# A change to a kernel

A Trainium2 kernel in raw Bass. Each change is traced through the code before it is run; then its result is given, and at the end why.

## The inputs

The reference program's inputs, by name, type and shape:

~~~text
x: float32 [4, 512, 128]
ctx_1024: float32 [4, 154, 128]
L0_attn_w_attn: float32 [128, 384]
L0_attn_w_proj: float32 [128, 128]
L0_xattn_Wq: float32 [128, 128]
L0_xattn_bq: float32 [128]
L0_xattn_Wk: float32 [128, 128]
L0_xattn_bk: float32 [128]
L0_xattn_Wv: float32 [128, 128]
L0_xattn_bv: float32 [128]
L0_xattn_Wo: float32 [128, 128]
L0_xattn_bo: float32 [128]
L0_ffn_weights: float32 [128, 128]
L0_ffn_scale: float32 [128]
L0_ffn_bias: float32 [128]
L1_attn_w_qkv: float32 [128, 384]
L1_attn_b_qkv: float32 [384]
L1_attn_w_out: float32 [128, 128]
L1_attn_b_out: float32 [128]
L1_xattn_w_q: float32 [128, 128]
L1_xattn_b_q: float32 [128]
L1_xattn_w_k: float32 [128, 128]
L1_xattn_b_k: float32 [128]
L1_xattn_w_v: float32 [128, 128]
L1_xattn_b_v: float32 [128]
L1_xattn_w_o: float32 [128, 128]
L1_xattn_b_o: float32 [128]
L1_ffn_w_freq_real: float32 [128, 128]
L1_ffn_w_freq_imag: float32 [128, 128]
L1_ffn_bias: float32 [128]
~~~

## The kernel

This version passes the check below. Parts that the changes do not touch are left out, as marked.

~~~python
from contextlib import ExitStack
import numpy as np
import concourse.bass as bass
from concourse import mybir
F32 = mybir.dt.float32
F32R = mybir.dt.float32r
ACT = mybir.ActivationFunctionType
ALU = mybir.AluOpType
AX = mybir.AxisListType
P = 128
B, T, D = 4, 512, 128
S = 154
H, DH = 16, 8
G, J = 4, 4
TT = T // P
SPLIT = 32
ROWS = 3 * SPLIT
VW = 32
HALF = VW // 2
GROUPS = (0, 2, 1, 3)
TAIL = 32
TAIL_AT = S - TAIL
NS = 2
PAIRS = B // NS
SCALE = float(DH) ** -0.5
EPS_LN = 1e-5
EPS_DEN = 1e-6
MAX_VAL = 100.0
LIN, X0, FFN0, SELF, X1, FFN1 = range(6)
ATTN = (LIN, X0, SELF, X1)
def constants():
    r = np.arange(P)
    k = 2 * np.pi * ((r[:, None] * r[None, :]) % D) / D
    parts = {
        "ident": np.eye(P),
        "cos": np.cos(k),
# ... lines 37 to 45 left out
    n = 0
    for name, a in parts.items():
        at[name] = (n, n + a.shape[1])
        n += a.shape[1]
        out.append(a.astype(np.float32))
    return at, np.ascontiguousarray(np.concatenate(out, axis=1))
CONST_AT, CONST = constants()
def attention_steps(s, layer):
    shifts, scores, values = [], [], []
    for place, g in enumerate(GROUPS):
        if layer == LIN:
            scores += [("lin_scores", s, layer, g, p) for p in range(2)]
            values += [("lin_values", s, layer, g, p) for p in range(2)]
            continue
        shifts += [("max", s, layer, g, qt, j) for qt in range(TT) for j in range(J if layer == SELF else 2)]
        shifts += [("split", s, layer, g), ("shift", s, layer, g)]
        if layer == SELF:
            scores += [("scores", s, layer, g, kt, half) for kt in range(TT) for half in range(2)]
            values += [("values", s, layer, g, kt) for kt in range(TT)]
        else:
            scores += [("xscores", s, layer, g, part) for part in range(3)]
            values += [("xvalues", s, layer, g)]
    return shifts, scores, values
def unit_of(step):
    kind, s, layer, g = step[:4]
    return {"scores": ("values", s, layer, g, step[4]), "xscores": ("xvalues", s, layer, g),
            "lin_scores": ("lin_values", s, layer, g, step[4])}[kind]
def needs(step):
    kind, s = step[:2]
    if kind == "load":
        return []
    layer = step[2] if kind != "store" else FFN1
    q, k, v = [(n, s, layer) for n in (("q", "kx", "vx") if layer in (X0, X1) else ("q", "k", "v"))]
    if kind == "xt":
        return [("load", s) if layer == LIN else ("ln", s, layer - 1)]
    if kind in ("q", "k", "kx", "v", "vx", "ktok"):
        return [("xt", s, layer)]
    if kind == "state":
        return [v, q, ("ktok", s, layer)] + ([("state", s, layer, step[3] - 1)] if step[3] else [])
    if kind in ("max", "lin_scores"):
        return [q, k]
    if kind == "split":
        g = step[3]
        place = GROUPS.index(g)
        return [("max", s, layer, g, TT - 1, J - 1 if layer == SELF else 1)] + \
               ([("shift", s, layer, GROUPS[place - 2])] if place >= 2 else [])
    if kind == "shift":
        return [("split", s, layer, step[3])]
    if kind in ("scores", "xscores"):
        return [("shift", s, layer, step[3]), k]
    if kind == "values":
        return [("scores", *step[1:], 1), v]
    if kind == "xvalues":
        return [("xscores", *step[1:], 2), v]
    if kind == "lin_values":
        return [("lin_scores", *step[1:]), ("state", s, layer, TT - 2)]
    if kind == "norm":
        return [("xvalues", s, layer, GROUPS[-1]) if layer in (X0, X1) else
                ("values", s, layer, GROUPS[-1], TT - 1) if layer == SELF else ("lin_values", s, layer, GROUPS[-1], 1)]
    if kind == "turn":
        return [("norm", s, layer, n) for n in range(TT // 2)]
    if kind == "y":
        return [("xt" if layer in (FFN0, FFN1) else "turn", s, layer)]
    if kind in ("ln", "store"):
        return [("y" if kind == "ln" else "ln", s, layer)]
    raise ValueError(kind)
def stages(step):
    kind = step[0]
    lin = len(step) > 2 and step[2] == LIN
    if kind == "load":
        return [("queue", 2.5)], 0
    if kind == "store":
        return [("queue", 2.0)], 0
    if kind in ("xt", "turn"):
        return [("pe", .9), ("act", .5)], 1
    if kind == "q":
        return ([("pe", .9), ("dve", .6), ("act", .5), ("dve", .6), ("act", .5), ("dve", .4), ("dma", 5.)], 3) if lin \
            else ([("pe", .9), ("act", .5), ("dve", .6), ("dma", 5.)], 2)
    if kind == "k":
        return ([("pe", .9), ("dve", .6), ("act", .5), ("dve", .6), ("act", .5), ("dve", .4), ("dma", 9.)], 3) if lin \
            else ([("pe", .9), ("act", .5), ("dve", .6), ("dma", 9.)], 2)
    if kind == "kx":
        return [("pe", .3), ("act", .3), ("dve", .3), ("dma", 8.), ("pool", 1.)], 2
    if kind == "ktok":
        return [("pe", .9), ("dve", .6), ("act", .5), ("dve", .6)], 3
    if kind == "v":
        return [("pe", .9), ("dve", .9)], 1
    if kind == "vx":
        return [("pe", .7), ("dve", 1.5)], 1
    if kind == "state":
        return [("pe", .9), ("dve", .65)], 1
    if kind == "max":
        return [("pe", .22 if step[2] == SELF else .14), ("dve", .58 if step[2] == SELF else .4)], 1
    if kind == "split":
        return [("dve", .5)], 0
    if kind == "shift":
        return [("pe", .28), ("act", .4)], 1
    if kind in ("scores", "xscores"):
        return ([("pe", .22), ("act", .5)], 1) if kind == "xscores" and step[4] == 2 else \
               ([("pe", .44), ("act", .93)], 1)
    if kind == "lin_scores":
        return [("pe", .6), ("dve", 1.2)], 1
    if kind in ("values", "xvalues", "lin_values"):
        return ([("pe", .9), ("act", .5)] if ("heads_out", step) in signals(step) else [("pe", .9)]), 0
    if kind == "norm":
        return [("pe", .9), ("dve", 1.1)], 1
    if kind == "y":
        return [("pe", .9), ("dve", 2.), ("pool", .4)], 1
    if kind == "ln":
        return [("dve", .6)], 0
    raise ValueError(kind)
def plan():
    every = {}
    sequences = []
    scores, values = [], []
    for s in range(NS):
        chain = [("load", s)]
        for layer in ATTN:
            names = {LIN: ("xt", "q", "k", "v", "ktok"), SELF: ("xt", "k", "q", "v")}.get(layer, ("xt", "kx", "q", "vx"))
            chain += [(n, s, layer) for n in names]
            if layer == LIN:
                chain += [("state", s, layer, c) for c in range(TT - 1)]
            chain += [("norm", s, layer, n) for n in range(TT // 2)] + \
                     [("turn", s, layer), ("y", s, layer), ("ln", s, layer)]
            if layer in (X0, X1):
                chain += [("xt", s, layer + 1), ("y", s, layer + 1), ("ln", s, layer + 1)]
        chain.append(("store", s))
        sequences.append(chain)
    for layer in ATTN:
        for s in range(NS):
            m, sc, va = attention_steps(s, layer)
            sequences.append(m)
            scores += sc
            values += va
    sequences += [scores, values]
    every = [x for seq in sequences for x in seq]
    last_scores = {unit_of(x): x for x in scores}
    users = {x: [] for x in every}
    for x in every:
        for y in needs(x):
            users[y].append(x)
    for seq in (scores, values):
        for a, b in zip(seq, seq[1:]):
            users[a].append(b)
    way = {}
    def length(x):
        if x not in way:
            way[x] = sum(t for _, t in stages(x)[0]) + max((length(u) for u in users[x]), default=0.0)
        return way[x]
    free = dict.fromkeys(("pe", "act", "dve", "pool", "dma", "queue"), 0.0)
    banks = {"misc": [0.0], "score": [0.0, 0.0], "max": [0.0, 0.0], "heads": [0.0]}
    end, units_done = {}, 0
    out = []
    def bank_of(step):
        kind = step[0]
        if kind in ("scores", "xscores", "lin_scores"):
            return "score"
        return "max" if kind == "max" else "misc" if kind in MISC_KINDS else None
    def times(step):
        parts, frees = stages(step)
        t = max((end[x] for x in needs(step)), default=0.0) + LAG
        bank = bank_of(step)
        if bank:
            t = max(t, banks[bank][0] + LAG)
        if step in HEADS_START:
            t = max(t, banks["heads"][0] + LAG)
        begun, begin, stall = [], None, 0.0
        now = dict(free)
        for n, (eng, dur) in enumerate(parts):
            start = max(t, now[eng])
            if n == 0:
                begin = start
            if eng in ("pe", "act", "dve"):
                stall += STALL[eng] * max(0.0, start - max(now[eng], free["pe"] - SLACK))
            t = start + dur
            now[eng] = t
            begun.append(t)
            t += LAG
        return begin, stall, begun, now, frees
    heads = [list(seq) for seq in sequences]
    while any(heads):
        best = None
        for n, seq in enumerate(heads):
            if not seq:
                continue
            x = seq[0]
            if any(y not in end for y in needs(x)):
                continue
            if x[0] in ("scores", "xscores", "lin_scores") and values.index(unit_of(x)) >= units_done + 2:
                continue
            if out and STATE_OPEN(out) and bank_of(x) == "misc" and x[0:3] != STATE_OPEN(out):
                continue
            begin, stall, begun, now, frees = times(x)
            key = begin + stall - WAY * length(x)
            if best is None or key < best[0]:
                best = (key, n, x, begun, now, frees)
        assert best, [h[0] for h in heads if h]
        _, n, x, begun, now, frees = best
        heads[n].pop(0)
        free.update(now)
        end[x] = begun[-1]
        bank = bank_of(x)
        if bank:
            banks[bank] = banks[bank][1:] + [begun[frees]]
        if x[0] in VALUES_KINDS:
            units_done += 1
            if ("heads_out", x) in signals(x):
                banks["heads"] = [begun[-1]]
        out.append(x)
    return out, max(end.values())
MISC_KINDS = ("xt", "q", "k", "kx", "v", "vx", "ktok", "state", "shift", "norm", "turn", "y")
VALUES_KINDS = ("values", "lin_values", "xvalues")
HEADS_START = {x for s in range(NS) for layer in ATTN for x in attention_steps(s, layer)[2]
               if x[3] < G // 2 and (len(x) == 4 or x[4] == 0)}
def STATE_OPEN(out):
    for x in reversed(out):
        if x[0] in MISC_KINDS:
            return x[0:3] if x[0] == "state" and x[3] < TT - 2 else None
    return None
LAG = .2
WAY = .05
STALL = {"pe": 0., "act": .2, "dve": .2}
SLACK = 1.0
BIAS_AFTER = {LIN: X0, FFN0: SELF, SELF: X1, X1: FFN1}
def signals(step):
    kind, rest = step[0], step[1:]
    s = rest[0]
    if kind in ("xt", "v", "turn", "norm", "state", "vx"):
        return [("misc_full", step), ("misc_free", step)]
    if kind in ("q", "k", "ktok"):
        out = [("misc_full", step), ("misc_free", step)]
        if rest[1] == LIN:
            out += [("clipped", step), ("exped", step)]
        if kind != "ktok":
            out += [("hi", step)]
            if rest[1] == LIN:
                out += [("lo", step)]
        return out
    if kind == "kx":
        return [("misc_full", step), ("misc_free", step), ("hi", step), ("tail", step)]
    if kind == "max":
        return [("max_full", step), ("max_free", step)]
    if kind == "split":
        return [("shift_split", step)]
    if kind == "shift":
        return [("misc_full", step), ("misc_free", step)]
    if kind in ("scores", "xscores"):
        return [("scores_full", step), ("probs", step)]
    if kind == "lin_scores":
        return [("scores_full", step), ("masked", step)]
    if kind in ("values", "lin_values", "xvalues"):
        out = [("values_done", step)]
        if rest[2] >= G // 2 and (kind == "xvalues" or rest[3] == (TT if kind == "values" else 2) - 1):
            out.append(("heads_out", step))
        return out
    if kind == "y":
        return [("misc_full", step), ("misc_free", step), (f"var{s}", step), (f"rstd{s}", step)]
    if kind == "ln":
        out = [(f"x{s}", step)]
        if rest[1] in BIAS_AFTER:
            out.append((f"xb{s}", step))
        return out
    return []
STEPS, _ = plan()
def count():
    value, total = {}, {}
    for step in STEPS:
        for name, key in signals(step):
            total[name] = total.get(name, 0) + 1
            value[name, key] = total[name]
    return value, total
VALUE, TOTAL = count()
def ring(kinds, size):
    place, last, n, held = {}, {}, 0, [None] * size
    for step in STEPS:
        if step[0] in kinds:
            place[step] = n % size
            last[step] = held[n % size]
            held[n % size] = step
            n += 1
    return place, last, held
SCORE_PLACE, SCORE_LAST, SCORE_HELD = ring(("scores", "xscores", "lin_scores"), 2)
MAX_PLACE, MAX_LAST, MAX_HELD = ring(("max",), 2)
MISC = [x for x in STEPS if any(name == "misc_full" for name, _ in signals(x))]
MISC_LAST = {b: a for a, b in zip(MISC, MISC[1:])}
UNITS = [x for x in STEPS if x[0] in VALUES_KINDS]
UNIT_AT = {x: n for n, x in enumerate(UNITS)}
HEADS_OUT = [x for x in UNITS if ("heads_out", x) in signals(x)]
HEADS_LAST = {b: a for a, b in zip(HEADS_OUT, HEADS_OUT[1:])}
PRIMED = ("misc_free", "probs", "masked", "max_free", "heads_out", "x0", "x1")
K_STEPS = [[x for x in STEPS if x[0] in ("k", "kx") and x[1] == s] for s in range(NS)]
K_LAST = {b: a for steps in K_STEPS for a, b in zip(steps, steps[1:])}
def bank_end(unit):
    kind, s, layer, g = unit[:4]
    return next(x for x in HEADS_OUT if x[:3] == (kind, s, layer) and x[3] % 2 == g % 2)
def chain_length():
    n = 0
    for step in STEPS:
        if step[0] == "split":
            n += 1
        if step[0] == "norm":
            n += 2 if step[2] == LIN else 1
        if step[0] == "y":
            n += 4 if step[2] == FFN0 else 2
    return n
DVE_CHAIN = chain_length()
def build(nc, x, ctxT, w_lin, w_lin_proj, wx0, bx0, bx0_row, w_ffn0, ffn0_row, w_self, b_self, b_self_row, w_self_out,
          wx1, bx1, bx1_row, w_freq, ffn1_row, const, out):
    with ExitStack() as ctx:
        def sb(name, shape, dt=F32):
            return ctx.enter_context(nc.sbuf_tensor(name, shape, dt))
        def sem(name):
            return ctx.enter_context(nc.semaphore(name))
        C = sb("C", [P, CONST.shape[1]])
        table = {name: C[:, a:b] for name, (a, b) in CONST_AT.items()}
        ident = table["ident"]
        WL = sb("WL", [P, 3 * D])
        WLP = sb("WLP", [P, D])
        WX = [sb(f"WX{i}", [P, 4, D]) for i in range(2)]
        BX = [sb(f"BX{i}", [P, 2]) for i in range(2)]
        BXR = [sb(f"BXR{i}", [P, 2, D]) for i in range(2)]
        WS = sb("WS", [P, 3 * D])
        BS = sb("BS", [P, 2])
        BSR = sb("BSR", [P, 2, D])
        WSO = sb("WSO", [P, D])
        WF0 = sb("WF0", [P, D])
        F0R = sb("F0R", [P, 2, D])
        WFR = sb("WFR", [P, 2, D])
        F1R = sb("F1R", [P, D])
        WF1 = sb("WF1", [P, D])
        GT = sb("GT", [P, 2, D])
        identr = sb("identr", [P, P], F32R)
        zeros = sb("zeros", [P, T])
        halves = sb("halves", [P, TT])
        def each(name, shape, dt=F32):
            return [sb(f"{name}{s}", shape, dt) for s in range(NS)]
        X = each("X", [P, TT, D])
        XB = each("XB", [P, TT, D])
        XT = each("XT", [P, T])
        CT = each("CT", [P, S])
        SM = each("SM", [P, TT - 1, H * VW])
        QS = each("QS", [P, G, T], F32R)
        KM = each("KM", [P, G, J, T], F32R)
        KT = each("KT", [P, G, J * TAIL], F32R)
        VA = each("VA", [P, TT, H * VW])
        VT = each("VT", [P, G, J * VW])
        OT = each("OT", [P, G // 2, T])
        OC = each("OC", [P, T])
        NEG = each("NEG", [P, G, TT, J])
        NMP = [[sb(f"NMP{s}{i}", [P, TT, P], F32R) for i in range(2)] for s in range(NS)]
        O = each("O", [P, TT, D])
        Z = each("Z", [P, TT, D])
        ST6 = each("ST6", [P, TT, 6])
        MV = each("MV", [P, TT, 2])
        VE = each("VE", [P, TT])
        RST = each("RST", [P, TT])
        REC = each("REC", [P, 2 * H])
        QF = [OC[s][:, :] for s in range(NS)]
        KF = [OT[s][:, 0, :] for s in range(NS)]
        KTOK = [OT[s][:, 1, :].rearrange("p (t d) -> p t d", t=TT) for s in range(NS)]
        T1 = [XB[s][:, :, :].rearrange("p t d -> p (t d)") for s in range(NS)]
        T2 = [SM[s][:, TT - 2, :] for s in range(NS)]
        HI = [SM[s][:, 0, :].bitcast(F32R) for s in range(NS)]
        LO = [SM[s][:, 1, :].bitcast(F32R) for s in range(NS)]
        KHI = [Z[s][:, :, :].rearrange("p t d -> p (t d)").bitcast(F32R) for s in range(NS)]
        KLO = [O[s][:, :, :].rearrange("p t d -> p (t d)").bitcast(F32R) for s in range(NS)]
        MARK = sb("MARK", [P, 1])
        PR = sb("PR", [P, 2, J, T])
        PT = sb("PT", [P, 2, T])
        BVM = sb("BVM", [P, 2, D])
        SC = [ctx.enter_context(nc.psum_tensor(f"SC{i}", [P, 2, T], F32)) for i in range(2)]
        MX = [ctx.enter_context(nc.psum_tensor(f"MX{i}", [P, T], F32)) for i in range(2)]
        OTP = ctx.enter_context(nc.psum_tensor("OTP", [P, T], F32))
        MISCP = ctx.enter_context(nc.psum_tensor("MISCP", [P, T], F32))
        QD = [nc.dram_tensor(f"QD{s}", (2, P, T), F32, kind="Internal").ap() for s in range(NS)]
        KD = [nc.dram_tensor(f"KD{s}", (2, P, T), F32, kind="Internal").ap() for s in range(NS)]
        sems = {name: sem(name) for name in TOTAL}
        weights_in = sem("weights_in")
        prep_gpsimd = sem("prep_gpsimd")
        prep_vector = sem("prep_vector")
        prep_tensor = sem("prep_tensor")
        x_in = [sem(f"x_in{s}") for s in range(NS)]
# ... lines 428 to 434 left out
        def done(eng, it, name, key):
            eng.wait_ge(sems[name], it * TOTAL[name] + VALUE[name, key] + (name in PRIMED))
        def earlier(eng, it, name):
            assert name in PRIMED
            eng.wait_ge(sems[name], it * TOTAL[name] + 1)
        def misc_empty(eng, it, step):
            if step in MISC_LAST:
                done(eng, it, "misc_free", MISC_LAST[step])
            else:
                earlier(eng, it, "misc_free")
        def score_empty(eng, it, step):
            last = SCORE_LAST[step]
            if last is None:
                earlier(eng, it, "probs")
                earlier(eng, it, "masked")
            else:
                done(eng, it, "masked" if last[0] == "lin_scores" else "probs", last)
        def heads_out_free(eng, it, unit):
            end = bank_end(unit)
            if end in HEADS_LAST:
                done(eng, it, "heads_out", HEADS_LAST[end])
            else:
                earlier(eng, it, "heads_out")
        def v_columns(tile, at, n):
            first = tile[:, at:at + 1]
            return bass.AP(tensor=tile.tensor, offset=first.offset,
                           ap=[list(tile.ap[0]), [H // 2 * VW + HALF, 2], [VW, H // 2], [1, n]])
        def x_key(s, layer):
            return ("ln", s, layer - 1)
        def w_q(layer):
            return {LIN: WL[:, 0:D], SELF: WS[:, 0:D], X0: WX[0][:, 0, :], X1: WX[1][:, 0, :]}[layer]
        def w_k(layer):
            return {LIN: WL[:, D:2 * D], SELF: WS[:, D:2 * D], X0: WX[0][:, 1, :], X1: WX[1][:, 1, :]}[layer]
        def w_v(layer):
            return {LIN: WL[:, 2 * D:], SELF: WS[:, 2 * D:], X0: WX[0][:, 2, :], X1: WX[1][:, 2, :]}[layer]
        def w_out(layer):
            return {LIN: WLP[:, :], SELF: WSO[:, :], X0: WX[0][:, 3, :], X1: WX[1][:, 3, :],
                    FFN0: WF0[:, :], FFN1: WF1[:, :]}[layer]
        def qk_bias(layer, which):
            return {SELF: BS, X0: BX[0], X1: BX[1]}[layer][:, which:which + 1]
        def v_bias(layer):
            return {SELF: BSR, X0: BXR[0], X1: BXR[1]}[layer][:, 0, :]
        def out_bias(layer):
            return {SELF: BSR[:, 1, :], X0: BXR[0][:, 1, :], X1: BXR[1][:, 1, :], FFN1: F1R[:, :]}[layer]
        def spread(row, n):
            return bass.AP(tensor=row.tensor, offset=row.offset, ap=[list(row.ap[0]), [0, n], list(row.ap[-1])])
        LOADS = {}
        loads_total = {}
        for step in STEPS:
            if step[0] in ("q", "k", "kx"):
                name = ("q" if step[0] == "q" else "k", step[1])
                loads_total[name] = loads_total.get(name, 0) + 1
                LOADS[step] = loads_total[name]
        def landed(eng, it, step):
            name = ("q" if step[0] == "q" else "k", step[1])
            s = step[1]
            eng.wait_ge(q_in[s] if step[0] == "q" else k_in[s],
                        (it * loads_total[name] + LOADS[step]) * 16 * (3 if step[0] == "q" else 3 * J))
        NW = 17
        N_GPREP = 2 + NS * 5 + 1
        N_VPREP = 5 + 2 + J * (1 + 3 * NS)
        block = ctx.enter_context(nc.Block())
        @block.sync
        def _(sp):
# ... lines 499 to 502 left out
                             (WS[:, :], w_self), (BS[:, :], b_self), (BSR[:, :, :], row(b_self_row)),
                             (WSO[:, :], w_self_out), (WF0[:, :], w_ffn0), (F0R[:, :, :], row(ffn0_row)),
                             (WFR[:, :, :], w_freq), (F1R[:, :], row(ffn1_row))):
                sp.dma_start(dst, src).then_inc(weights_in, 16)
            sp.wait_ge(prep_vector, N_VPREP)
            for s in range(NS):
                for g in range(G):
                    sp.dma_start(KM[s][ROWS:P, g, :, :].bitcast(F32), PR[ROWS:P, 0, :, :]).then_inc(aug_in, 16)
            sp.wait_ge(prep_gpsimd, N_GPREP)
            with sp.Fori(0, PAIRS) as it:
                for step in STEPS:
                    kind, s = step[0], step[1]
                    if kind in ("q", "k", "kx"):
                        done(sp, it, "lo" if step[2] == LIN else "misc_free", step)
                        n = S if kind == "kx" else T
                        hi, lo = (HI[s], LO[s]) if kind == "q" else (KHI[s], KLO[s])
                        name, out_sem, in_sem, dram = ("q", q_out[s], q_in[s], QD[s]) if kind == "q" else \
                                                      ("k", k_out[s], k_in[s], KD[s])
                        sp.dma_start(dram[0, :, 0:n], hi[:, 0:n].bitcast(F32)).then_inc(out_sem, 16)
                        sp.dma_start(dram[1, :, 0:n], lo[:, 0:n].bitcast(F32)).then_inc(out_sem, 16)
                        sp.wait_ge(out_sem, (it * loads_total[name, s] + LOADS[step]) * 32)
                        if kind == "q":
                            for blk, part in enumerate((0, 0, 1)):
                                r = slice(SPLIT * blk, SPLIT * blk + SPLIT)
                                sp.dma_start(QS[s][r, :, :].bitcast(F32),
                                             dram[part].rearrange("(g r) t -> r g t", g=G)).then_inc(in_sem, 16)
                            continue
                        for j in range(J):
                            for blk, part in enumerate((0, 1, 0)):
                                r = SPLIT * blk + DH * j
                                src = dram[part].rearrange("(g j d) t -> j d g t", g=G, j=J)[j, :, :, 0:n]
                                sp.dma_start(KM[s][r:r + DH, :, j, 0:n].bitcast(F32), src).then_inc(in_sem, 16)
        @block.gpsimd
        def _(pool):
# ... lines 537 to 552 left out
            with pool.Fori(0, PAIRS) as it:
                for step in STEPS:
                    kind, s = step[0], step[1]
                    if kind == "kx":
                        landed(pool, it, step)
                        nc.gpsimd.tensor_tensor(KT[s][0:ROWS, :, :].rearrange("p g (j n) -> p (g j) n", j=J),
# ... lines 559 to 574 left out
        def _(act):
# ... lines 576 to 580 left out
            with act.Fori(0, PAIRS) as it:
                for step in STEPS:
                    kind, s = step[0], step[1]
                    if kind == "load":
                        earlier(act, it, f"x{s}")
                        act.wait_ge(stored[s], it * 16 + 1)
# ... lines 587 to 590 left out
                    if kind == "store":
                        done(act, it, f"x{s}", ("ln", s, FFN1))
                        act.dma_start(out[bass.ds(it * NS + s, 1), :, :].rearrange("b (t p) d -> p (b t) d", p=P),
                                     X[s][:, :, :]).then_inc(stored[s], 16)
                    if kind == "xt":
                        done(act, it, "misc_full", step)
                        nc.scalar.activation(XT[s][:, :], MISCP[:, :], ACT.Copy).then_inc(sems["misc_free"], 1)
                    if kind == "turn":
                        done(act, it, "misc_full", step)
                        nc.scalar.activation(OC[s][:, :], MISCP[:, :], ACT.Copy).then_inc(sems["misc_free"], 1)
                    if kind in ("q", "k", "ktok") and step[2] == LIN:
                        done(act, it, "clipped", step)
                        nc.scalar.activation(T2[s], T1[s], ACT.Exp).then_inc(sems["exped"], 1)
                        if kind != "ktok":
                            done(act, it, "misc_free", step)
                            nc.scalar.activation((HI if kind == "q" else KHI)[s][:, :],
                                                 (QF if kind == "q" else KF)[s], ACT.Copy)\
                              .then_inc(sems["hi"], 1)
                    elif kind in ("q", "k", "kx"):
                        n = S if kind == "kx" else T
                        done(act, it, "misc_full", step)
                        if step in K_LAST:
                            landed(act, it, K_LAST[step])
                        nc.scalar.activation((HI if kind == "q" else KHI)[s][:, 0:n], MISCP[:, 0:n], ACT.Identity,
                                             bias=qk_bias(step[2], 0 if kind == "q" else 1)).then_inc(sems["hi"], 1)
                    if kind == "shift":
                        done(act, it, "misc_full", step)
                        nc.scalar.activation(QS[s][ROWS:P, step[3], :], MISCP[ROWS:P, :], ACT.Copy)\
                          .then_inc(sems["misc_free"], 1)
                    if kind == "scores":
                        _, _, layer, g, kt, half = step
                        place = SCORE_PLACE[step]
                        unit = UNIT_AT[("values", s, layer, g, kt)]
                        done(act, it, "scores_full", step)
                        if unit >= 2:
                            done(act, it, "values_done", UNITS[unit - 2])
                        nc.scalar.activation(PR[:, unit % 2, 2 * half:2 * half + 2, :], SC[place][:, :, :], ACT.Exp,
                                             scale=SCALE).then_inc(sems["probs"], 1)
                    if kind == "xscores":
                        _, _, layer, g, part = step
                        place = SCORE_PLACE[step]
                        unit = UNIT_AT[("xvalues", s, layer, g)]
                        done(act, it, "scores_full", step)
                        if unit >= 2:
                            done(act, it, "values_done", UNITS[unit - 2])
                        if part < 2:
                            nc.scalar.activation(PR[:, unit % 2, 2 * part:2 * part + 2, :], SC[place][:, :, :],
                                                 ACT.Exp, scale=SCALE).then_inc(sems["probs"], 1)
                        else:
# ... lines 640 to 647 left out
        def _(dve):
# ... lines 649 to 681 left out
            with dve.Fori(0, PAIRS) as it:
                chain = [0]
                CH = DVE_CHAIN
                def link(ins):
                    chain[0] += 1
                    ins.then_inc(dve_self, 1)
                    dve.wait_ge(dve_self, it * CH + chain[0])
                for step in STEPS:
                    kind, s = step[0], step[1]
                    if kind in ("q", "k", "ktok") and step[2] == LIN:
                        done(dve, it, "misc_full", step)
                        nc.vector.tensor_scalar(T1[s], MISCP[:, :], 0.0, None, ALU.min).then_inc(sems["clipped"], 1)
                        done(dve, it, "exped", step)
                        dst = {"q": QF[s], "k": KF[s], "ktok": OT[s][:, 1, :]}[kind]
                        nc.vector.scalar_tensor_tensor(dst, MISCP[:, :], 0.0, T2[s], ALU.max, ALU.add)\
                          .then_inc(sems["misc_free"], 1)
                        if kind != "ktok":
                            done(dve, it, "hi", step)
                            done(dve, it, "misc_free", step)
                            nc.vector.tensor_tensor((LO if kind == "q" else KLO)[s][:, :], dst,
                                                    (HI if kind == "q" else KHI)[s][:, :].bitcast(F32), ALU.subtract)\
                              .then_inc(sems["lo"], 1)
                    elif kind in ("q", "k", "kx"):
                        n = S if kind == "kx" else T
                        hi, lo = (HI[s], LO[s]) if kind == "q" else (KHI[s], KLO[s])
                        done(dve, it, "hi", step)
                        nc.vector.scalar_tensor_tensor(lo[:, 0:n], MISCP[:, 0:n],
                                                       qk_bias(step[2], 0 if kind == "q" else 1),
                                                       hi[:, 0:n].bitcast(F32), ALU.add, ALU.subtract)\
                          .then_inc(sems["misc_free"], 1)
                    if kind == "v":
                        done(dve, it, "misc_full", step)
                        for tt in range(TT):
                            dst = v_columns(VA[s][:, tt, :], 0, DH)
                            src = MISCP[:, tt * D:tt * D + D].rearrange("p (u h c) -> p u h c", u=2, c=DH)
                            if step[2] == LIN:
                                ins = nc.vector.tensor_copy(dst, src)
                            else:
                                vb = v_bias(step[2]).rearrange("p (u h c) -> p u h c", u=2, c=DH)
                                ins = nc.vector.tensor_tensor(dst, src, vb, ALU.add)
                        ins.then_inc(sems["misc_free"], 1)
                    if kind == "vx":
                        i = 0 if step[2] == X0 else 1
                        done(dve, it, "misc_full", step)
                        vb = v_bias(step[2]).rearrange("p (u h c) -> p u h c", u=2, c=DH)
# ... lines 727 to 739 left out
                        ins.then_inc(sems["misc_free"], 1)
                    if kind == "state":
                        done(dve, it, "misc_full", step)
                        if step[3] == 0:
                            landed(dve, it, ("q", s, LIN))
                        nc.vector.tensor_tensor(SM[s][:, step[3], :], MISCP[:, :], table["blockdiag"], ALU.mult)\
                          .then_inc(sems["misc_free"], 1)
                    if kind == "lin_scores":
                        _, _, layer, g, p = step
                        place = SCORE_PLACE[step]
# ... lines 750 to 759 left out
                    if kind == "max":
                        _, _, layer, g, qt, j = step
                        done(dve, it, "max_full", step)
                        place = MAX_PLACE[step]
                        if layer == SELF:
                            src, dst = MX[place][:, :], NEG[s][:, g, qt, j:j + 1]
                        else:
# ... lines 767 to 769 left out
                    if kind == "split":
                        _, _, layer, g = step
                        place = GROUPS.index(g)
                        done(dve, it, "max_free", [x for x in STEPS if x[0:4] == ("max", s, layer, g)][-1])
                        if place >= 2:
                            done(dve, it, "misc_free", ("shift", s, layer, GROUPS[place - 2]))
                        nmp = NMP[s][place % 2]
                        hi = nmp[:, :, ROWS:ROWS + J]
                        link(nc.vector.tensor_copy(hi, NEG[s][:, g, :, :]))
                        nc.vector.tensor_tensor(nmp[:, :, ROWS + J:ROWS + 2 * J], NEG[s][:, g, :, :],
                                                hi.bitcast(F32), ALU.subtract).then_inc(sems["shift_split"], 1)
                    if kind == "norm":
                        _, _, layer, n = step
                        done(dve, it, "misc_full", step)
                        m = MISCP[:, :].rearrange("p (t b u c) -> p t b u c", t=2, u=2, c=HALF)
                        den = MISCP[:, :].rearrange("p (b c) -> p b c", c=HALF)[:, :, DH]
                        if layer == LIN:
                            link(nc.vector.tensor_scalar(REC[s][:, :], den, EPS_DEN, None, ALU.add))
                            den = REC[s][:, :]
# ... lines 789 to 796 left out
                        ins.then_inc(sems["misc_free"], 1)
                    if kind == "y":
# ... lines 799 to 805 left out
                            ins.then_inc(sems["misc_free"], 1)
# ... lines 807 to 809 left out
                        else:
                            res = X[s] if layer == LIN else XB[s]
                            if layer != LIN:
                                done(dve, it, f"xb{s}", ("ln", s, layer - 1))
                            nc.vector.tensor_tensor(z, y, res[:, :, :], ALU.add).then_inc(sems["misc_free"], 1)
# ... lines 815 to 824 left out
                    if kind == "ln":
# ... lines 826 to 829 left out
                        ins.then_inc(sems[f"x{s}"], 1)
                assert chain[0] == CH, chain[0]
        @block.tensor
        def _(pe):
# ... lines 834 to 846 left out
            with pe.Fori(0, PAIRS) as it:
                for step in STEPS:
                    kind, s = step[0], step[1]
                    if kind == "xt":
                        if step[2] == LIN:
                            pe.wait_ge(x_in[s], it * 32 + 32)
                        else:
# ... lines 854 to 858 left out
                    if kind in ("q", "k"):
                        misc_empty(pe, it, step)
                        mm(MISCP[:, :], (w_q if kind == "q" else w_k)(step[2]), XT[s][:, :], start=True, stop=True)\
                            .then_inc(sems["misc_full"], 1)
                    if kind == "kx":
                        misc_empty(pe, it, step)
                        pe.wait_ge(x_in[s], it * 32 + 32)
                        mm(MISCP[:, 0:S], w_k(step[2]), CT[s][:, :], start=True, stop=True)\
                            .then_inc(sems["misc_full"], 1)
                    if kind == "vx":
                        misc_empty(pe, it, step)
                        mm(MISCP[:, 0:D], CT[s][:, 0:P], w_v(step[2]), start=True, stop=True)
# ... lines 871 to 873 left out
                        ins.then_inc(sems["misc_full"], 1)
                    if kind in ("v", "ktok"):
                        misc_empty(pe, it, step)
                        w = w_v(step[2]) if kind == "v" else w_k(step[2])
# ... lines 878 to 880 left out
                    if kind == "state":
                        c = step[3]
                        misc_empty(pe, it, step)
                        mm(MISCP[:, :], KTOK[s][:, c, :], VA[s][:, c, :], start=(c == 0), stop=True,
                           skip_group_check=True).then_inc(sems["misc_full"], 1)
                    if kind == "lin_scores":
                        _, _, layer, g, p = step
                        if p == 0:
# ... lines 889 to 899 left out
                    if kind == "lin_values":
                        _, _, layer, g, p = step
                        unit = UNIT_AT[step]
                        done(pe, it, "masked", ("lin_scores", s, layer, g, p))
                        if p == 0:
                            if g < G // 2:
# ... lines 906 to 908 left out
                        for c in range(2):
# ... lines 910 to 914 left out
                            for j in range(J):
                                h = g * J + j
                                ins = mm(OTP[VW * j:VW * j + VW, t], VA[s][:, n, h * VW:h * VW + VW],
                                         PR[:, unit % 2, c, j * P:j * P + P], start=(n == 0 and g < G // 2), stop=True,
                                         skip_group_check=True)
                        ins.then_inc(sems["values_done"], 1)
                    if kind == "max":
                        _, _, layer, g, qt, j = step
                        if qt == 0 and j == 0:
                            if g == 0:
                                landed(pe, it, ("q", s, layer))
# ... lines 926 to 1023 left out
def kernel(**inputs):
# ... lines 1025 to 1053 left out
    args = [nc.dram_tensor(k, v.shape, _mybir.dt.from_np(v.dtype), kind="ExternalInput").ap()
            for k, v in arrays.items()]
    args.append(nc.dram_tensor("out_0_dram", (B, T, D), _mybir.dt.from_np(_np.dtype("float32")),
# ... lines 1057 to 1061 left out
~~~

## The check

Each version is built for the chip and then run in the instruction-level simulator with its race detector on. The run must end, and the outputs must be finite and agree with the reference within bounds. A version can fail by a data race, a semaphore race, a deadlock, NaN or inf, wrong values, a read of memory that it has not written, or a refusal by the build. The simulator fills memory that was never written with NaN and refuses most reads of bytes that still belong to an earlier tile.

## Change 1, to the kernel above

~~~diff
--- before.py
+++ after.py
@@ -78,7 +78,9 @@
     q, k, v = [(n, s, layer) for n in (("q", "kx", "vx") if layer in (X0, X1) else ("q", "k", "v"))]
     if kind == "xt":
         return [("load", s) if layer == LIN else ("ln", s, layer - 1)]
-    if kind in ("q", "k", "kx", "v", "vx", "ktok"):
+    if kind == "kx":
+        return [attention_steps(s, layer - 1)[1][-1]]
+    if kind in ("q", "k", "v", "vx", "ktok"):
         return [("xt", s, layer)]
     if kind == "state":
         return [v, q, ("ktok", s, layer)] + ([("state", s, layer, step[3] - 1)] if step[3] else [])
@@ -155,13 +157,11 @@
         return [("dve", .6)], 0
     raise ValueError(kind)
 def plan():
-    every = {}
     sequences = []
-    scores, values = [], []
     for s in range(NS):
         chain = [("load", s)]
         for layer in ATTN:
-            names = {LIN: ("xt", "q", "k", "v", "ktok"), SELF: ("xt", "k", "q", "v")}.get(layer, ("xt", "kx", "q", "vx"))
+            names = {LIN: ("xt", "q", "k", "v", "ktok"), SELF: ("xt", "k", "q", "v")}.get(layer, ("xt", "q", "vx"))
             chain += [(n, s, layer) for n in names]
             if layer == LIN:
                 chain += [("state", s, layer, c) for c in range(TT - 1)]
@@ -170,23 +170,18 @@
             if layer in (X0, X1):
                 chain += [("xt", s, layer + 1), ("y", s, layer + 1), ("ln", s, layer + 1)]
         chain.append(("store", s))
-        sequences.append(chain)
-    for layer in ATTN:
-        for s in range(NS):
-            m, sc, va = attention_steps(s, layer)
-            sequences.append(m)
-            scores += sc
-            values += va
-    sequences += [scores, values]
+        sequences += [chain, [("kx", s, X0), ("kx", s, X1)]]
+        parts = [attention_steps(s, layer) for layer in ATTN]
+        sequences += [[x for part in parts for x in part[n]] for n in range(3)]
     every = [x for seq in sequences for x in seq]
-    last_scores = {unit_of(x): x for x in scores}
     users = {x: [] for x in every}
     for x in every:
         for y in needs(x):
             users[y].append(x)
-    for seq in (scores, values):
-        for a, b in zip(seq, seq[1:]):
-            users[a].append(b)
+    for seq in sequences:
+        if seq[0][0] not in ("load", "kx"):
+            for a, b in zip(seq, seq[1:]):
+                users[a].append(b)
     way = {}
     def length(x):
         if x not in way:
@@ -194,11 +189,15 @@
         return way[x]
     free = dict.fromkeys(("pe", "act", "dve", "pool", "dma", "queue"), 0.0)
     banks = {"misc": [0.0], "score": [0.0, 0.0], "max": [0.0, 0.0], "heads": [0.0]}
-    end, units_done = {}, 0
+    end, opened, units_done = {}, [], 0
+    scores_left = {}
+    for x in every:
+        if x[0] in SCORES_KINDS:
+            scores_left[bank_id(x)] = scores_left.get(bank_id(x), 0) + 1
     out = []
     def bank_of(step):
         kind = step[0]
-        if kind in ("scores", "xscores", "lin_scores"):
+        if kind in SCORES_KINDS:
             return "score"
         return "max" if kind == "max" else "misc" if kind in MISC_KINDS else None
     def times(step):
@@ -231,7 +230,12 @@
             x = seq[0]
             if any(y not in end for y in needs(x)):
                 continue
-            if x[0] in ("scores", "xscores", "lin_scores") and values.index(unit_of(x)) >= units_done + 2:
+            if x[0] in SCORES_KINDS:
+                u = unit_of(x)
+                if u not in opened and (len(opened) >= units_done + 2 or (
+                        opened and bank_id(opened[-1]) != bank_id(x) and scores_left[bank_id(opened[-1])])):
+                    continue
+            if x[0] in VALUES_KINDS and opened[units_done] != x:
                 continue
             if out and STATE_OPEN(out) and bank_of(x) == "misc" and x[0:3] != STATE_OPEN(out):
                 continue
@@ -247,6 +251,10 @@
         bank = bank_of(x)
         if bank:
             banks[bank] = banks[bank][1:] + [begun[frees]]
+        if x[0] in SCORES_KINDS:
+            if unit_of(x) not in opened:
+                opened.append(unit_of(x))
+            scores_left[bank_id(x)] -= 1
         if x[0] in VALUES_KINDS:
             units_done += 1
             if ("heads_out", x) in signals(x):
@@ -255,16 +263,19 @@
     return out, max(end.values())
 MISC_KINDS = ("xt", "q", "k", "kx", "v", "vx", "ktok", "state", "shift", "norm", "turn", "y")
 VALUES_KINDS = ("values", "lin_values", "xvalues")
+SCORES_KINDS = ("scores", "xscores", "lin_scores")
 HEADS_START = {x for s in range(NS) for layer in ATTN for x in attention_steps(s, layer)[2]
                if x[3] < G // 2 and (len(x) == 4 or x[4] == 0)}
+def bank_id(step):
+    return step[1], step[2], step[3] % 2
 def STATE_OPEN(out):
     for x in reversed(out):
         if x[0] in MISC_KINDS:
             return x[0:3] if x[0] == "state" and x[3] < TT - 2 else None
     return None
 LAG = .2
-WAY = .05
-STALL = {"pe": 0., "act": .2, "dve": .2}
+WAY = 0.
+STALL = {"pe": 0., "act": 0., "dve": 0.}
 SLACK = 1.0
 BIAS_AFTER = {LIN: X0, FFN0: SELF, SELF: X1, X1: FFN1}
 def signals(step):
@@ -409,6 +420,9 @@
         LO = [SM[s][:, 1, :].bitcast(F32R) for s in range(NS)]
         KHI = [Z[s][:, :, :].rearrange("p t d -> p (t d)").bitcast(F32R) for s in range(NS)]
         KLO = [O[s][:, :, :].rearrange("p t d -> p (t d)").bitcast(F32R) for s in range(NS)]
+        KXH = each("KXH", [P, S], F32R)
+        KXL = each("KXL", [P, S], F32R)
+        SPLITS = {"q": (HI, LO), "k": (KHI, KLO), "kx": (KXH, KXL)}
         MARK = sb("MARK", [P, 1])
         PR = sb("PR", [P, 2, J, T])
         PT = sb("PT", [P, 2, T])
@@ -515,7 +529,7 @@
                     if kind in ("q", "k", "kx"):
                         done(sp, it, "lo" if step[2] == LIN else "misc_free", step)
                         n = S if kind == "kx" else T
-                        hi, lo = (HI[s], LO[s]) if kind == "q" else (KHI[s], KLO[s])
+                        hi, lo = [part[s] for part in SPLITS[kind]]
                         name, out_sem, in_sem, dram = ("q", q_out[s], q_in[s], QD[s]) if kind == "q" else \
                                                       ("k", k_out[s], k_in[s], KD[s])
                         sp.dma_start(dram[0, :, 0:n], hi[:, 0:n].bitcast(F32)).then_inc(out_sem, 16)
@@ -611,7 +625,7 @@
                         done(act, it, "misc_full", step)
                         if step in K_LAST:
                             landed(act, it, K_LAST[step])
-                        nc.scalar.activation((HI if kind == "q" else KHI)[s][:, 0:n], MISCP[:, 0:n], ACT.Identity,
+                        nc.scalar.activation(SPLITS[kind][0][s][:, 0:n], MISCP[:, 0:n], ACT.Identity,
                                              bias=qk_bias(step[2], 0 if kind == "q" else 1)).then_inc(sems["hi"], 1)
                     if kind == "shift":
                         done(act, it, "misc_full", step)
@@ -703,7 +717,7 @@
                               .then_inc(sems["lo"], 1)
                     elif kind in ("q", "k", "kx"):
                         n = S if kind == "kx" else T
-                        hi, lo = (HI[s], LO[s]) if kind == "q" else (KHI[s], KLO[s])
+                        hi, lo = [part[s] for part in SPLITS[kind]]
                         done(dve, it, "hi", step)
                         nc.vector.scalar_tensor_tensor(lo[:, 0:n], MISCP[:, 0:n],
                                                        qk_bias(step[2], 0 if kind == "q" else 1),
~~~

### Trace

1. The hunks in order:
 - `needs`: `kx` now depends on `attention_steps(s, layer - 1)[1][-1]`, not on `xt`.
 - `plan`, sequences: `kx` leaves the chain for its own list. Shifts, scores and values become three lists per sample over all layers.
 - `plan`, path edges: every list except the chain and the `kx` list gets neighbour edges.
 - `plan`, state: `opened`, `scores_left` and `bank_id` replace the fixed unit order.
 - `WAY` and `STALL` become 0, so the greedy order changes.
 - `build`: new `KXH`, `KXL`, `[P, S]` F32R per sample, and `SPLITS`.
 - SP, ACT and DVE: `hi`, `lo` come from `SPLITS[kind]`; semaphores and PSUM banks are unchanged.

2. Does the planner run? X0 = 1 gives layer 0, so `kx` needs `("lin_scores", s, 0, 3, 1)`. X1 = 4 gives layer 3, so it needs `("scores", s, 3, 3, 3, 1)`. Both exist. The new edges go forward only: scores of a layer, then `kx`, then `max` of the next. Each list is nonempty; the shift list starts with a `max` of X0. A sample has 152 shift steps, 64 scores and 32 values. `length` recurses through at most a few hundred nodes, and sample-to-sample edges are gone, so the depth does not grow.

3. Can `assert best` fire? A new unit is refused when two are outstanding, or while the last opened bank has scores left and belongs to another `bank_id`. Take sample 0 inside (0, X0, 0): group 0 has 3 parts and group 2 has 3. Group 2's split stands behind the shift of group 0 in its list, and those misc steps are not blocked by `opened`. Values of the oldest unit need `v`, `vx` or `state`, which need no score of another sample. `opened[units_done]` is in range because a value's needs include its last score, so its unit was opened and not counted done. No stuck state follows.

4. Do samples mix in the one `OTP` bank? `GROUPS` is 0, 2, 1, 3, so parity 0 then parity 1. `scores_left` for (s, SELF, 0) starts at 16 and another bank opens only at 0. Values follow `opened`, so groups 0 and 2 stay contiguous. `HEADS_LAST` comes from the actual order in `STEPS`, and `heads_out_free` waits for the preceding evacuation before a start. The accumulation with `start=(n == 0 and g < G // 2)` is therefore not interrupted by the other sample.

5. `PR` slots: units per sample are 8 + 4 + 16 + 4 = 32, 64 in all. Unit 0 uses slot 0, unit 1 slot 1, a middle unit 33 slot 1, the last, 63, slot 1. The ACT branches wait `values_done` of `UNITS[unit - 2]`; the planner emitted that value before opening the unit, so the wait points backwards. The DVE masking lines are partly left out. For units 0 and 1 of the next trip, `scores_full` comes from a matmul issued after every old value matmul, and the Trainium skill's TensorE page states that matmuls complete in program order. Mixing lin and exp units is handled by `done(eng, it, "masked" if last[0] == "lin_scores" else "probs", last)`.

6. Does the early `kx` overwrite `KM[s]` under a reader? SP loads it after `done(sp, it, ... "misc_free", step)`. That increment follows `hi`, which follows the `misc_full` of the `kx` matmul. PE issues that matmul after the last scores of the preceding attention, and in SELF every `max` precedes a split, shift and scores of its group. By in-order matmul completion all `KM` reads have ended. The ACT probs (or DVE masks) of those scores also precede `kx` on their own queues and have waited `scores_full`. Later `lin_values` read `SM`, `QF`, `VA`, `PR`, not `KM`. Closed.

7. Why separate buffers matter: `KHI` aliases `Z[s]` and `KLO` aliases `O[s]`, which `norm` and `y` of the previous layer still use while `kx` now runs. Any remaining use of the aliases for `kx`? ACT writes `SPLITS[kind][0][s][:, 0:n]`, DVE writes `lo[:, 0:n]`, SP reads both from `SPLITS`. All three sites are changed. The LIN branches keep `KHI`, `KLO` for `k` only.

8. First write and reuse of `KXH`: ACT writes columns 0:154 and DVE writes `KXL` over the same columns before SP reads them. At X1, ACT waits `landed(act, it, K_LAST[step])`, the SELF `k`; the counts are cumulative, so the X0 loads and the DRAM stores before them are finished. On the second trip, X0 waits for LIN `k` at `it * loads_total + 1`, which includes the former X1. With 4 loads per trip and 12 DMAs each, the thresholds are 192, 384, 576, 768, then 960. `KD` is protected by the same wait.

9. `k` order: `K_STEPS` must be LIN, X0, SELF, X1. X0 needs lin scores, which need `k`; SELF `k` sits after the X0 chain; X1 needs SELF scores. That holds, so no `k_in` threshold is met by a foreign increment.

10. `KT[s]` on Pool: `landed(pool, it, step)` comes first. Old `KT` readers belong to the previous cross layer or trip, earlier on PE than the `kx` matmul. Pool now stalls on `kx` ahead of `y` of the previous layer; does DVE waiting `rstd` close a cycle? DVE's `kx` part precedes that `y` in `STEPS`, SP needs only that, so the load ends and Pool continues.

11. `MISCP`: the `kx` matmul calls `misc_empty`, whose predecessor is taken from `STEPS`, and `STATE_OPEN` refuses it inside an open `state` group. `CT[s]` is guarded by `pe.wait_ge(x_in[s], it * 32 + 32)`, and its reload waits for the last `x{s}`, which lies beyond the X1 scores.

12. Operands: `KXH` and `KXL` start on all 128 partitions, F32R like `QS`, which ACT already writes. DVE's inputs are MISCP (PSUM), the bias and `hi`: one PSUM tensor input, within the skill's PSUM rule.

13. Space: 4 tensors of 616 bytes add 2464 per partition. Visible buffers: weights about 18,472, per-sample 2 × 81,032, `PR`, `PT`, `BVM`, `MARK` 21,508, so about 202,044 before `C`. About 208 KiB leaves about 10,800; `C` has to stay below about 8,300. Its parts are partly left out, so the sum cannot be formed. Known pieces `ident`, `cos`, `blockdiag` take 3072. This stays the open risk.

14. Weighing: no printed line gives a race, cycle or stale read. The riskiest new access is the early DMA into `KM[s]` while the old layer is finishing, closed by `needs` for `kx` together with `done(sp, it, ... "misc_free", step)`. The residual is the space left for `C`. Forecast: the version should pass.

Verdict before the run: it passes the check (chance of passing: 83 in 100).

### Result

The version passed the check.

## Why change 1 passed

A near version failed with a data race:

~~~text
RaceCondition: Single-core race (core 0)
WRITE(Z0) without proper synchronization with prior op READ(Z0) which is DVE instruction #92, but this WRITE is only synchronized with DVE instructions through #91.
Prior Instruction I-1746 : DVE BNStats wait:S[misc_free]>=R[DVE_tmp_1743] out=[dt.float32@ST60_set:[[24, 128], [1, 6]]] in=[dt.float32@Z0_set:[[512, 128], [1, 128]]] 
Current Instruction I-543 : ACT Activation wait:S[k_in0]>=R[Activation_tmp_540] out=[dt.float32r@Z0_set:[[512, 128], [1, 154]]] in=[dt.float32@MISCP_set:[[512, 128], [1, 154]], dt.float32@BX0_set+1:[[2, 128], [1, 1]], 1, 0] func=ActivationFunctionType.Identity  update:S[hi]++1
~~~

From that version to this one:

~~~diff
--- before.py
+++ after.py
@@ -80,5 +80,5 @@
         return [("load", s) if layer == LIN else ("ln", s, layer - 1)]
     if kind == "kx":
-        return [attention_steps(s, layer - 1 if layer == X0 else SELF)[1][-1]]
+        return [attention_steps(s, layer - 1)[1][-1]]
     if kind in ("q", "k", "v", "vx", "ktok"):
         return [("xt", s, layer)]
@@ -421,4 +421,7 @@
         KHI = [Z[s][:, :, :].rearrange("p t d -> p (t d)").bitcast(F32R) for s in range(NS)]
         KLO = [O[s][:, :, :].rearrange("p t d -> p (t d)").bitcast(F32R) for s in range(NS)]
+        KXH = each("KXH", [P, S], F32R)
+        KXL = each("KXL", [P, S], F32R)
+        SPLITS = {"q": (HI, LO), "k": (KHI, KLO), "kx": (KXH, KXL)}
         MARK = sb("MARK", [P, 1])
         PR = sb("PR", [P, 2, J, T])
@@ -527,5 +530,5 @@
                         done(sp, it, "lo" if step[2] == LIN else "misc_free", step)
                         n = S if kind == "kx" else T
-                        hi, lo = (HI[s], LO[s]) if kind == "q" else (KHI[s], KLO[s])
+                        hi, lo = [part[s] for part in SPLITS[kind]]
                         name, out_sem, in_sem, dram = ("q", q_out[s], q_in[s], QD[s]) if kind == "q" else \
                                                       ("k", k_out[s], k_in[s], KD[s])
@@ -623,5 +626,5 @@
                         if step in K_LAST:
                             landed(act, it, K_LAST[step])
-                        nc.scalar.activation((HI if kind == "q" else KHI)[s][:, 0:n], MISCP[:, 0:n], ACT.Identity,
+                        nc.scalar.activation(SPLITS[kind][0][s][:, 0:n], MISCP[:, 0:n], ACT.Identity,
                                              bias=qk_bias(step[2], 0 if kind == "q" else 1)).then_inc(sems["hi"], 1)
                     if kind == "shift":
@@ -715,5 +718,5 @@
                     elif kind in ("q", "k", "kx"):
                         n = S if kind == "kx" else T
-                        hi, lo = (HI[s], LO[s]) if kind == "q" else (KHI[s], KLO[s])
+                        hi, lo = [part[s] for part in SPLITS[kind]]
                         done(dve, it, "hi", step)
                         nc.vector.scalar_tensor_tensor(lo[:, 0:n], MISCP[:, 0:n],
~~~

The place that could most easily break is the storage of the `kx` split once `kx` no longer follows `xt`. In the original, `kx` needed `("xt", s, layer)`, and `xt` needed the previous layer's `ln`, so the DVE had finished with `Z[s]` before ACT wrote it under the name `KHI`. Change 1 makes `kx` need only the last score step of the previous attention, so `kx` of X0 may run while LIN's `norm`, `y` and `ln` are still working.

`KHI` is a view of `Z[s]` and `KLO` of `O[s]`. The near version kept both for `kx`. Its message names the pair: DVE BNStats reading `Z0`, and an ACT Activation writing `Z0` over 154 columns with a `BX0` bias, which is `kx` of X0 for sample 0. That BNStats is likely LIN's `y`.

This version is kept right by `SPLITS = {..., "kx": (KXH, KXL)}`, used at all three places: the ACT write, the DVE write and the SP read. Reuse at X1 is held by `landed(act, it, K_LAST[step])`. The differing `needs` line is inert, because X1 - 1 equals SELF. The deciding rule, that a write must be ordered after a prior read on another engine, comes from the message.

On a chip. No chip run of this version is shown, and a pass in the simulator leaves that open.

The trace in hindsight. Step 7 decided it: `KHI` aliases `Z[s]`, and every `kx` use moved to `SPLITS`; step 8 closed reuse. Step 14 instead ranked the `KM[s]` DMA as the riskiest access. Step 2's "so the depth does not grow" is unsupported: the new edges chain the 152 shift steps, against 128 score steps in the old two-sample chain.

The recounted 152, 64, 32, the 192-step thresholds and the 202,044 bytes hold. The build settles step 13's doubt about `C`, and the planner doubts of steps 2 and 3. Step 5 on masking, step 6 on `lin_values`, step 10 on Pool and `KT`, and step 11 on the `CT` load rested partly on left-out lines. The wait that step 5 quotes for mixing lin and exp units stands in `score_empty` and follows `SCORE_LAST`, so it orders reuse of the `SC` places and not of the `PR` slots.

To carry over. When a change lets a step start before the previous layer has ended, list every buffer view the step writes and check which older tensor each view aliases. Then check that all writers and readers moved to the new storage.
